# A change to a kernel

A Trainium2 kernel in raw Bass. Each change is traced through the code before it is run; then its result is given, and at the end why.

## The inputs

From the reference program:

~~~python
kernel_name = 'mk_dlrm_tower_d1_rec_r8_9c14e2'
~~~

The reference program's inputs, by name, type and shape:

~~~text
r_dense_t: float32 [2048, 256]
ids: int32 [2048, 26]
tbl_0: float32 [1250, 64]
tbl_1: float32 [1000, 64]
tbl_2: float32 [12500, 64]
tbl_3: float32 [1250, 64]
tbl_4: float32 [125000, 64]
tbl_5: float32 [125000, 64]
tbl_6: float32 [125000, 64]
tbl_7: float32 [1000, 64]
tbl_8: float32 [12500, 64]
tbl_9: float32 [1000, 64]
tbl_10: float32 [1250, 64]
tbl_11: float32 [1250, 64]
tbl_12: float32 [12500, 64]
tbl_13: float32 [12500, 64]
tbl_14: float32 [1250, 64]
tbl_15: float32 [12500, 64]
tbl_16: float32 [12500, 64]
tbl_17: float32 [1250, 64]
tbl_18: float32 [1250, 64]
tbl_19: float32 [1250, 64]
tbl_20: float32 [1250, 64]
tbl_21: float32 [1250, 64]
tbl_22: float32 [1250, 64]
tbl_23: float32 [1250, 64]
tbl_24: float32 [1000, 64]
tbl_25: float32 [12500, 64]
W_top1: float32 [768, 512]
b_top1: float32 [512]
W_top2: float32 [512, 256]
b_top2: float32 [256]
W_top3: float32 [256, 1]
L0_rec_Wd: float32 [128, 256]
L0_rec_gd: float32 [128]
L0_rec_bd: float32 [128]
L0_rec_Ws: float32 [128, 64]
L0_rec_gs: float32 [128]
L0_rec_bs: float32 [128]
L0_rec_Wsi: float32 [32, 26]
L0_rec_gsi: float32 [32]
L0_rec_bsi: float32 [32]
L0_rec_Wl: float32 [512, 528]
L0_rec_gl: float32 [512]
L0_rec_bl: float32 [512]
~~~

## The kernel

This version passes the check below. Parts that the changes do not touch are left out, as marked.

~~~python
from contextlib import ExitStack
import numpy as np
import concourse.bass as bass
from concourse import mybir
F32 = mybir.dt.float32
I32 = mybir.dt.int32
ALU = mybir.AluOpType
ACT = mybir.ActivationFunctionType
AX_X = mybir.AxisListType.X
P = 128
B = 2048
N_SP, D = 26, 64
D_DENSE = 256
E = 128
PROJ = 32
MAXD, USED = 512, 384
H1, H2 = 512, 256
EPS = 1e-5
PIECE = 2048
TILE = 128
TILES = B // TILE
BLK = TILE // 2
CHUNKS = BLK * N_SP // P
GROUPS = [range(0, 4), range(4, 7), range(7, 10), range(10, 13)]
BANK = 512
SPB = BANK // PROJ
MIX_BANKS = BLK // SPB
HALF = P // 2
SPH = SPB // 2
QUAD = 4
ONE, X, Y0 = 0, 1, 2
STEPS = 5
BLOCKS = 7
ITEMS = BLOCKS * STEPS
PAD = Y0 + PROJ
QUADS = TILE // QUAD
PLACES = [(0, 0), (33, 4), (65, 8), (97, 14), (115, 19), (89, 24), (61, 29)]
SUM_X_ROW, CONST_ROW = 32, 64
ZBANKS = 4
BANKS = MIX_BANKS
QUARTERS = BANKS * TILES
TAIL = QUARTERS - BANKS
ZQUADS = SPB * 2 // QUAD
Z_MOVES = len(PLACES) * 16
Z_OUT = 1 * 16
COLS = [("gd", 1), ("bd", 1), ("gsi_p", 1), ("bsi_p", 1), ("gsi_q", STEPS), ("bsi_q", STEPS), ("gl", 3), ("bl", 3),
        ("b1", 4), ("b2", 2)]
def chunk_windows():
    out, at = [], 0
    for c in range(CHUNKS):
        first, last = c * HALF // N_SP, (c * HALF + HALF - 1) // N_SP
        while first <= last:
            bank = first // SPH
            end = min(last + 1, (bank + 1) * SPH)
            out.append((c, first, end - first, bank, at))
            at += end - first
            first = end
    return out, at
def block_rows(k):
    return PLACES[k][0], PROJ - PLACES[k][1]
def group_of(c):
    return next(g for g, chunks in enumerate(GROUPS) if c in chunks)
WINDOWS, WIN_COLS = chunk_windows()
def tower(nc, io):
    with ExitStack() as ctx:
        def sb(name, shape, dt=F32):
            return ctx.enter_context(nc.sbuf_tensor(name, shape, dt))
        def sem(name):
            return ctx.enter_context(nc.semaphore(name))
        bank_b, bank_c, bank_d = (
            ctx.enter_context(nc.psum_tensor(f"bank_{n}", [P, BANK], F32)) for n in "bcd")
        bank_aw = ctx.enter_context(nc.psum_tensor("bank_aw", [P, 2, BANK], F32))
        bank_z = ctx.enter_context(nc.psum_tensor("bank_z", [P, 3, BANK], F32))
        bank_a = bank_aw[:, 0, :]
        ident = sb("ident", [P, P])
        ones = sb("ones", [P, P])
        eps = sb("eps", [P, 1])
        ids_based = sb("ids_based", [P, (TILES + 1) * 2 * CHUNKS], I32)
        row_base, ids_all = ids_based[:, 0:2 * CHUNKS], ids_based[:, 2 * CHUNKS:]
        ws_t = sb("ws_t", [P, E])
        gs_row = sb("gs_row", [P, E])
# ... lines 82 to 94 left out
        w2 = sb("w2", [P, 4, H2])
        w3 = sb("w3", [P, 2])
        means = sb("means", [P, 160])
        warm = sb("warm", [P, 1])
        col = {}
        at = 0
        for name, n in COLS:
            col[name] = cols[:, at:at + n]
            at += n
        dense_t = sb("dense_t", [P, 2, B])
        x_t = sb("x_t", [P, B])
        sum_x = sb("sum_x", [P, B])
        rows = [sb(f"rows{i}", [P, CHUNKS, 2 * D]) for i in range(2)]
        rows_t = sb("rows_t", [P, CHUNKS, P])
        scaled = sb("scaled", [P, CHUNKS, 2 * D])
        row_var = sb("row_var", [P, 2 * CHUNKS])
        row_std = sb("row_std", [P, 2 * CHUNKS])
        row_r = sb("row_r", [P, 2 * CHUNKS])
        mixed = sb("mixed", [P, 2, BANK])
        y = sb("y", [P, 2, 2, BANK])
        y_sq = sb("y_sq", [P, 2, 2, BANK])
        y_var = sb("y_var", [P, MIX_BANKS, 2 * SPB])
        y_std = sb("y_std", [P, MIX_BANKS, 2 * SPB])
        r_vec = sb("r_vec", [P, QUADS, QUAD, ITEMS])
        zs = sb("zs", [P, BLOCKS, QUADS, STEPS])
        zd = sb("zd", [P, TILE, STEPS])
        l_sq = sb("l_sq", [P, MAXD])
        l_var = sb("l_var", [P, 1])
        l_std = sb("l_std", [P, 1])
        l_r = sb("l_r", [P, 1])
        z_row = sb("z_row", [P, USED])
        z_t = sb("z_t", [P, 3, TILE])
        h1 = sb("h1", [P, 4, TILE])
        h2 = sb("h2", [P, 2, TILE])
        x_row = [sb(f"x_row{i}", [P, 4, E]) for i in range(2)]
        x_var = sb("x_var", [P, TILES])
        x_std = sb("x_std", [P, TILES])
        x_r = sb("x_r", [P, TILES])
        out_row = sb("out_row", [1, B])
        s_ids, s_small, s_wsi, s_wl, s_dense, s_top = (
            sem(n) for n in ("ids_loaded", "small_loaded", "wsi_loaded", "wl_loaded", "dense_loaded", "top_loaded"))
        gathered = [[sem(f"gathered_{parity}_{g}") for g in range(len(GROUPS))] for parity in ("even", "odd")]
        ids_ready = sem("ids_ready")
        prep = sem("prep")
        pe_prep = sem("pe_prep")
        act_prep = sem("act_prep")
        fold_done = sem("fold_done")
        wl_scaled = sem("wl_scaled")
        wl_centred = sem("wl_centred")
        sum_x_done = sem("sum_x_done")
        sum_x_kept = sem("sum_x_kept")
        x_squared = sem("x_squared")
        turned = sem("turned")
        turned_kept = sem("turned_kept")
        gram_done = sem("gram_done")
        quad_done = sem("quad_done")
        var_done = sem("var_done")
        rstd_done = sem("rstd_done")
        rows_scaled = sem("rows_scaled")
        row_std_done = sem("row_std_done")
        mix_done = sem("mix_done")
# ... lines 156 to 181 left out
        bank_m = bank_a
        bank_t = bank_g = bank_z[:, 0, :]
        bank_i = bank_z[:, 1, :]
        y_r = bank_i[:, ZQUADS * ITEMS:ZQUADS * ITEMS + 2 * SPB]
# ... lines 186 to 188 left out
        bank_m2 = bank_aw[:, :, BANK // 2:]
        bank_lin = [bank_l] * (TILES - 2) + [bank_t] * 2
        bank_h1 = [bank_d] * (TILES - 2) + [bank_l, bank_m]
        bank_h2 = [bank_d] * (TILES - 1) + [bank_b]
        bank_o = [bank_d] * (TILES - 1) + [bank_c]
        zx = nc.dram_tensor("zx", (QUAD, PROJ, BLOCKS, QUADS, STEPS), F32, kind="Internal").ap()
        prep_at = {}
        def move_in(engine, k, moved):
            row, n = block_rows(k)
            lowest = PLACES[k][1]
            engine.dma_start(zd[row:row + n, :, :].rearrange("r (j g) i -> r j (g i)", j=QUAD),
                             zx[:, lowest:PROJ, k, :, :].rearrange("j p g i -> p j (g i)")).then_inc(moved, 16)
        block = ctx.enter_context(nc.Block())
        @block.vector
        def _(dve):
            count = [0]
            def step(ins, name=None):
                count[0] += 1
                ins.then_inc(prep, 1)
                if name:
                    assert name not in prep_at
                    prep_at[name] = count[0]
                dve.wait_ge(prep, count[0])
            v = nc.vector
            def add_row_base(first, end):
                v.tensor_tensor(ids_all[:, 2 * CHUNKS * first:2 * CHUNKS * end].rearrange("p (t n) -> p t n", t=end - first),
                                ids_all[:, 2 * CHUNKS * first:2 * CHUNKS * end].rearrange("p (t n) -> p t n", t=end - first),
                                row_base.rearrange("p (o n) -> p o n", o=1).broadcast_to([P, end - first, 2 * CHUNKS]),
                                ALU.add).then_inc(ids_ready, 1)
            dve.wait_ge(s_ids, 16)
            add_row_base(0, 1)
            add_row_base(1, TILES)
            step(v.memset(eps[:], EPS))
            step(v.memset(ones[:], 1.0), "constants")
            dve.wait_ge(s_small, 16 * 7)
            step(v.tensor_reduce(means[:, 0:1], ws_t[:], AX_X, ALU.add))
            step(v.tensor_scalar(means[:, 0:1], means[:, 0:1], -1.0 / E, None, ALU.mult))
            step(v.tensor_scalar(ws_t[:], ws_t[:], means[:, 0:1], None, ALU.add), "ws_centred")
            step(v.memset(gram[:], 0.0))
            step(v.tensor_tensor(gs_row[:], ws_t[:], gs_row[:], ALU.mult))
            dve.wait_ge(pe_prep, 1)
            step(v.tensor_copy(ws_e[:], bank_a[:, 0:P]), "ws_e")
            step(v.tensor_reduce(means[0:N_SP, 0:1], wsi_n[:], AX_X, ALU.add))
            step(v.tensor_scalar(means[0:N_SP, 0:1], means[0:N_SP, 0:1], -1.0 / PROJ, None, ALU.mult))
            step(v.tensor_scalar(wsi_n[:], wsi_n[:], means[0:N_SP, 0:1], None, ALU.add), "wsi_n")
            step(v.tensor_reduce(means[:, 0:2], wd_t[:], AX_X, ALU.add))
            step(v.tensor_scalar(means[:, 0:2], means[:, 0:2], -1.0 / E, None, ALU.mult))
            for i in range(2):
                step(v.tensor_scalar(wd_t[:, i, :], wd_t[:, i, :], means[:, i:i + 1], None, ALU.add),
                     "wd_centred" if i else None)
            dve.wait_ge(pe_prep, 2)
            for blk in range(2):
                half = slice(blk * D, (blk + 1) * D)
                step(v.tensor_scalar(gram[half, half], bank_b[half, half], 1.0 / E, None, ALU.mult),
                     "gram" if blk else None)
            dve.wait_ge(pe_prep, 3)
            step(v.tensor_copy(y_bias[:], bank_c[:, 0:PROJ]), "y_bias")
# ... lines 246 to 250 left out
            m = means[:, 0:WIN_COLS]
            step(v.tensor_reduce(m, wsi_b[:], AX_X, ALU.add))
            step(v.tensor_scalar(m, m, -1.0 / PROJ, None, ALU.mult))
            step(v.tensor_tensor(wsi_b[:], wsi_b[:],
                                 m.rearrange("p (w o) -> p w o", o=1).broadcast_to([P, WIN_COLS, PROJ]), ALU.add), "wsi_b")
            def scale_x(j):
                four = slice(4 * j, 4 * j + 4)
                dve.wait_ge(act_prep, j + 1)
                step(v.reciprocal(x_r[:, four], x_std[:, four]))
                if j >= 2:
                    dve.wait_ge(pe_prep, 8 + j - 2)
                step(v.tensor_tensor(x_row[j % 2][:], bank_four[j].rearrange("b (t e) -> b t e", t=4),
                                     x_r[:, four].rearrange("b (t o) -> b t o", o=1).broadcast_to([P, 4, E]),
                                     ALU.mult), f"x_row{j}")
            def finish_x(j):
                dve.wait_ge(pe_prep, 8 + j)
                step(v.tensor_scalar(x_t[:, j * BANK:(j + 1) * BANK], bank_d[:], col["gd"], col["bd"],
                                     ALU.mult, ALU.add), "end" if j == 3 else f"x{j}")
            def fold_weights():
                dve.wait_ge(s_wl, 16 * 3)
                bq = col["bsi_q"].rearrange("p (t o) -> p t o", o=1)
                fw = fold_w[:, :, 0:64]
                step(v.tensor_tensor(fw, mask_a[:].rearrange("p (o n) -> p o n", o=1).broadcast_to([P, STEPS, 64]),
                                     bq.broadcast_to([P, STEPS, 64]), ALU.mult))
                step(v.scalar_tensor_tensor(out=fw, in0=mask_b[:], scalar=col["bsi_p"], in1=fw, op0=ALU.mult,
                                            op1=ALU.add))
                step(v.tensor_scalar(fold_w[:, :, 64:65], bq, col["bsi_p"], float(E), ALU.mult, ALU.mult))
                step(v.tensor_scalar(col["gsi_q"], col["gsi_q"], col["gsi_p"], None, ALU.mult), "fold_w")
            def last_step_weights():
                dve.wait_ge(fold_done, 1)
                last = wl[:, 0, :]
                step(v.tensor_scalar(last, last, col["gsi_q"][:, 0:1], None, ALU.mult))
                step(v.tensor_scalar(wl[0:PROJ, 0, :], bank_l[0:PROJ, :], col["gsi_p"][0:PROJ, :], None, ALU.mult))
            def last_step_mean():
                last = wl[:, 0, :]
                for row in (SUM_X_ROW, CONST_ROW):
                    step(v.tensor_copy(wl[row:row + 1, 0, :], bank_l[row:row + 1, :]))
                step(v.tensor_reduce(means[:, 0:1], last, AX_X, ALU.add))
            def linear_means():
                dve.wait_ge(wl_scaled, STEPS - 1)
                step(v.tensor_scalar(means[:, 0:STEPS], means[:, 0:STEPS], -1.0 / MAXD, None, ALU.mult), "wl_means")
            def square_form(k):
                t, q = divmod(k, BANKS)
                dve.wait_ge(gram_done, k + 1)
                if t:
                    dve.wait_ge(mix_done, min(k - 2, BANKS * t))
                a, b = GROUPS[q][0], GROUPS[q][-1] + 1
                v.tensor_tensor(scaled[:, a:b, :], bank_g[:, 0:(b - a) * P].rearrange("p (c n) -> p c n", n=P),
                                rows[t % 2][:, a:b, :], ALU.mult).then_inc(quad_done, 1)
            def row_mean_square(k):
                t, q = divmod(k, BANKS)
                dve.wait_ge(quad_done, k + 1)
                if t:
                    dve.wait_ge(row_std_done, k - 3)
                a, b = GROUPS[q][0], GROUPS[q][-1] + 1
                v.tensor_reduce(row_var[:, 2 * a:2 * b], scaled[:, a:b, :].rearrange("p c (a d) -> p (c a) d", d=D),
                                AX_X, ALU.add).then_inc(var_done, 1)
            def row_reciprocal(k):
                t, q = divmod(k, BANKS)
                dve.wait_ge(row_std_done, k + 1)
                if t:
                    dve.wait_ge(rows_scaled, k - 3)
                a, b = GROUPS[q][0], GROUPS[q][-1] + 1
                v.reciprocal(row_r[:, 2 * a:2 * b], row_std[:, 2 * a:2 * b]).then_inc(rstd_done, 1)
            def scale_rows(k):
                t, q = divmod(k, BANKS)
                dve.wait_ge(rstd_done, k + 1)
                dve.wait_ge(var_done, k + 1)
                a, b = GROUPS[q][0], GROUPS[q][-1] + 1
                v.tensor_tensor(scaled[:, a:b, :].rearrange("p c (a d) -> p (c a) d", d=D),
                                rows[t % 2][:, a:b, :].rearrange("p c (a d) -> p (c a) d", d=D),
                                row_r[:, 2 * a:2 * b].rearrange("p (n o) -> p n o", o=1)
                                .broadcast_to([P, 2 * (b - a), D]), ALU.mult).then_inc(rows_scaled, 1)
            def keep_y(k, blk):
                dve.wait_ge(y_done, 2 * k + blk + 1)
                if k >= 2:
                    dve.wait_ge(y_squared, 2 * (k - 2) + blk + 1)
                    dve.wait_ge(r_ready, k - 1)
                v.tensor_tensor(
                    y[:, k % 2, blk, :].rearrange("e (s p) -> e s p", p=PROJ),
                    bank_y[blk][:].rearrange("e (s p) -> e s p", p=PROJ),
                    y_bias[:].rearrange("e (o p) -> e o p", o=1).broadcast_to([P, SPB, PROJ]),
                    ALU.add).then_inc(y_kept, 1)
            def y_mean_square(k):
                dve.wait_ge(y_squared, 2 * k + 2)
                if k >= BANKS:
                    dve.wait_ge(y_std_done, k - 3)
                v.tensor_reduce(y_var[:, k % BANKS, :], y_sq[:, k % 2, :, :].rearrange("e a (s p) -> e (a s) p", p=PROJ),
                                AX_X, ALU.add).then_inc(y_var_done, 1)
            def y_reciprocal(k):
                dve.wait_ge(y_std_done, k + 1)
                if k:
                    dve.wait_ge(zs_kept, k)
                    dve.wait_ge(r_ready, k)
                v.reciprocal(y_r, y_std[:, k % BANKS, :]).then_inc(y_r_done, 1)
            def y_scale(k, blk):
# ... lines 347 to 351 left out
                ins = v.tensor_tensor(
                    r_vec[:, quad:quad + SPB // QUAD, :, Y0:PAD],
                    y[:, k % 2, blk, :].rearrange("e (g s p) -> e g s p", g=SPB // QUAD, p=PROJ),
                    y_r[:, blk * SPB:(blk + 1) * SPB].rearrange("e (g s o) -> e g s o", s=QUAD, o=1)
                    .broadcast_to([P, SPB // QUAD, QUAD, PROJ]), ALU.mult)
                if blk:
                    ins.then_inc(r_ready, 1)
            def y_mean_square_block(k, blk):
                dve.wait_ge(y_squared, 2 * k + blk + 1)
                dve.wait_ge(y_std_done, k - 3)
                v.tensor_reduce(y_var[:, k % BANKS, blk * SPB:(blk + 1) * SPB],
                                y_sq[:, k % 2, blk, :].rearrange("e (s p) -> e s p", p=PROJ),
                                AX_X, ALU.add).then_inc(y_var_done, 1)
            def y_reciprocal_block(k, blk):
                dve.wait_ge(y_std_done, k + blk + 1)
                dve.wait_ge(zs_kept, k)
                part = slice(blk * SPB, (blk + 1) * SPB)
                v.reciprocal(y_r[:, part], y_std[:, k % BANKS, part]).then_inc(y_r_done, 1)
            def linear_reciprocal(t):
                dve.wait_ge(l_std_done, t + 1)
                if t:
                    dve.wait_ge(z_scaled, t)
                v.reciprocal(l_r[:], l_std[:]).then_inc(l_r_done, 1)
# ... lines 375 to 382 left out
            for w in range(QUARTERS):
                tile, q = divmod(w, BANKS)
                new, ahead, old = True, w + 1 < QUARTERS, w >= 1
                if old:
# ... lines 387 to 389 left out
                    y_scale(w - 1, 1)
                if q == 3 and 1 <= tile < TILES - 1:
                    linear_reciprocal(tile - 1)
                if ahead:
# ... lines 394 to 412 left out
                if w == 4:
                    last_step_mean()
                    linear_means()
            end = QUARTERS - 1
            y_mean_square_block(end, 0)
            y_mean_square_block(end, 1)
            for blk in range(2):
                y_reciprocal_block(end, blk)
                dve.wait_ge(y_r_done, end + blk + 1)
                y_scale(end, blk)
            linear_reciprocal(TILES - 2)
            linear_reciprocal(TILES - 1)
        @block.sync
        def _(sp):
            sp.dma_start(ids_based[:], io["ids_based"]).then_inc(s_ids, 16)
            for dst, src in ((ws_t, "ws_t"), (gs_row, "gs_row"), (ident, "ident"), (cols, "cols"),
                             (wd_t, "wd_t"), (wsi_n, "wsi_n"), (bs_row, "bs_row")):
                sp.dma_start(dst[:], io[src]).then_inc(s_small, 16)
            sp.dma_start(dense_t[:], io["dense_t"], max_dma_last_dim=PIECE).then_inc(s_dense, 16)
            sp.dma_start(wsi_b[:], io["wsi_b"], max_dma_last_dim=PIECE).then_inc(s_wsi, 16)
            for dst, src in ((wl, "wl"), (mask_a, "mask_a"), (mask_b, "mask_b")):
                sp.dma_start(dst[:], io[src], max_dma_last_dim=PIECE).then_inc(s_wl, 16)
            for dst, src in ((w1, "w1"), (w2, "w2"), (w3, "w3")):
                sp.dma_start(dst[:], io[src], max_dma_last_dim=PIECE).then_inc(s_top, 16)
            sp.wait_ge(prep, prep_at["zd"])
            for t in range(TILES - 1):
                sp.wait_ge(zs_kept, BANKS * (t + 1))
                if t:
                    sp.wait_ge(z_moved, Z_MOVES * t)
                sp.dma_start(zx.rearrange("j p k g i -> (j p) k g i"), zs[:]).then_inc(z_out, 16)
                sp.wait_ge(z_out, Z_OUT * (t + 1))
                if t:
                    sp.wait_ge(l_done, t)
                for k in range(BLOCKS):
                    move_in(sp, k, z_moved)
            sp.wait_ge(z_moved, Z_MOVES * (TILES - 1))
            for first, end in ((0, 3 * ZQUADS), (3 * ZQUADS, QUADS)):
                sp.wait_ge(zs_kept, BANKS * (TILES - 1) + end // ZQUADS)
                sp.dma_start(zx.rearrange("j p k g i -> (j p) k g i")[:, :, first:end, :], zs[:, :, first:end, :])\
                    .then_inc(z_out, 16)
            sp.wait_ge(z_out, Z_OUT * (TILES + 1))
            sp.wait_ge(l_done, TILES - 1)
            for k in range(2, BLOCKS):
                move_in(sp, k, z_moved)
            for first, end in ((0, TILES - 1), (TILES - 1, TILES)):
                sp.wait_ge(out_kept, end)
                sp.dma_start(io["out"].rearrange("b o -> o b")[:, first * TILE:end * TILE],
                             out_row[:, first * TILE:end * TILE]).then_inc(stored, 16)
            sp.wait_ge(stored, 32)
        @block.gpsimd
        def _(pool):
            def gather(k):
                t, q = divmod(k, BANKS)
                if k == 0:
                    pool.wait_ge(ids_ready, 1)
                if k == 1:
                    pool.wait_ge(ids_ready, 2)
                if t >= 2:
                    pool.wait_ge(rows_scaled, k - 2 * BANKS + 1)
                for c in GROUPS[q]:
                    for blk in range(2):
                        n = t * 2 * CHUNKS + 2 * c + blk
                        nc.gpsimd.indirect_dma_start(
                            rows[t % 2][:, c, D * blk:D * (blk + 1)], None, io["table"],
                            bass.IndirectOffsetOnAxis(ap=ids_all[:, n:n + 1], axis=0)).then_inc(gathered[t % 2][q], 16)
            for k in range(QUARTERS):
                gather(k)
            pool.wait_ge(z_out, Z_OUT * (TILES + 1))
            pool.wait_ge(l_done, TILES - 1)
            for k in range(2):
                move_in(nc.gpsimd, k, z_moved_last)
        @block.tensor
        def _(pe):
            pe.wait_ge(s_small, 16 * 7)
            pe.wait_ge(prep, prep_at["ws_centred"])
            pe.transpose(bank_a[:, 0:P], ws_t[:], ident[:]).then_inc(pe_prep, 1)
            pe.wait_ge(prep, prep_at["ws_e"])
            pe.matmul(bank_b[:, 0:P], ws_e[:], ws_e[:], start=True, stop=True).then_inc(pe_prep, 1)
# ... lines 491 to 494 left out
            def dense_product(j):
                for n in range(4):
                    first = (4 * j + n) * TILE
                    for i in range(2):
                        mm = pe.matmul(bank_four[j][:, n * E:(n + 1) * E], dense_t[:, i, first:first + TILE], wd_t[:, i, :],
                                       start=(i == 0), stop=(i == 1))
                mm.then_inc(pe_prep, 1)
            def turn_x(j):
                pe.wait_ge(prep, prep_at[f"x_row{j}"])
                if j:
                    pe.wait_ge(prep, prep_at[f"x{j - 1}"])
                for n in range(4):
                    mm = pe.transpose(bank_d[:, n * TILE:(n + 1) * TILE], x_row[j % 2][:, n, :], ident[:])
                mm.then_inc(pe_prep, 1)
            def fold():
                pe.wait_ge(prep, prep_at["fold_w"])
                for t in range(STEPS):
                    mm = pe.matmul(bank_l[0:65, :], fold_w[:, t, :], wl[:, t, :], start=(t == 0), stop=(t == STEPS - 1))
                mm.then_inc(fold_done, 1)
            def add_up_x(j):
                if j:
                    pe.wait_ge(sum_x_kept, j)
                else:
                    pe.wait_ge(prep, prep_at["end"])
                pe.matmul(bank_d[:], ones[:], x_t[:, j * BANK:(j + 1) * BANK], start=True, stop=True)\
                    .then_inc(sum_x_done, 1)
            def turn(k):
                t, q = divmod(k, BANKS)
                pe.wait_ge(gathered[t % 2][q], (t // 2 + 1) * (32 * len(GROUPS[q])))
                if k:
                    pe.wait_ge(quad_done, k)
                for n, c in enumerate(GROUPS[q]):
                    mm = pe.transpose(bank_t[:, n * P:(n + 1) * P], rows[t % 2][:, c, :], ident[:])
                mm.then_inc(turned, 1)
            def gram_product(k):
                pe.wait_ge(turned_kept, k + 1)
                for n, c in enumerate(GROUPS[k % BANKS]):
                    mm = pe.matmul(bank_g[:, n * P:(n + 1) * P], rows_t[:, c, :], gram[:], start=True, stop=True)
                mm.then_inc(gram_done, 1)
            def mix(k):
                q = k % BANKS
                if k == 0:
                    pe.wait_ge(prep, prep_at["wsi_b"])
                pe.wait_ge(rows_scaled, k + 1)
                if k:
                    pe.wait_ge(mix_kept, k)
                wins = [w for w in WINDOWS if w[3] == q]
                for n, (c, s0, num, _, w0) in enumerate(wins):
                    o = (s0 - q * SPH) * PROJ
                    for h in range(2):
                        half = slice(HALF * h, HALF * (h + 1))
                        mm = pe.matmul(bank_m2[:, h, o:o + num * PROJ], scaled[half, c, :], wsi_b[half, w0:w0 + num, :],
                                       start=(n == 0), stop=(n == len(wins) - 1), skip_group_check=True)
                mm.then_inc(mix_done, 1)
            def project(k):
                pe.wait_ge(mix_kept, k + 1)
                for blk in range(2):
                    half = slice(D * blk, D * (blk + 1))
                    if k:
                        pe.wait_ge(y_kept, 2 * (k - 1) + blk + 1)
                    else:
                        pe.wait_ge(prep, prep_at[f"x_row{blk}"])
                    pe.matmul(bank_y[blk][:], gs_row[half, :], mixed[half, k % 2, :], start=True, stop=True)\
                        .then_inc(y_done, 1)
            def interact(k):
                t, q = divmod(k, BANKS)
                if q == 0:
                    pe.wait_ge(x_placed, t + 1)
# ... lines 563 to 567 left out
                for n in range(ZQUADS):
                    for s in range(QUAD):
                        own = r_vec[:, ZQUADS * q + n, s, :]
                        mm = pe.matmul(bank_i[PROJ * s:PROJ * (s + 1), n * ITEMS:(n + 1) * ITEMS],
                                       own[:, Y0:PAD], own, start=True, stop=True)
                mm.then_inc(z_done, 1)
            def linear(t, steps):
                if steps[0] == 0:
# ... lines 576 to 581 left out
                    if t == TILES - 2:
                        pe.wait_ge(quad_done, QUARTERS)
                    if t:
                        pe.wait_ge(z_kept, t)
                    else:
                        pe.wait_ge(wl_centred, STEPS)
                for s in steps:
                    mm = pe.matmul(bank_lin[t], zd[:, :, s], wl[:, s, :], start=(s == 0), stop=(s == STEPS - 1))
                if steps[-1] == STEPS - 1:
                    mm.then_inc(l_done, 1)
            def turn_z(t):
                pe.wait_ge(z_scaled, t + 1)
                for c in range(3):
                    mm = pe.transpose(bank_lin[t][:, c * P:(c + 1) * P], z_row[:, c * P:(c + 1) * P], ident[:])
                mm.then_inc(z_turned, 1)
            def first_dense(t):
                if t == 0:
# ... lines 599 to 611 left out
            def first_layer(t, parts):
                if parts[0] == 0:
                    pe.wait_ge(z_kept, t + 1)
                for k in parts:
                    for c in range(3):
                        mm = pe.matmul(bank_h1[t][:, k * TILE:(k + 1) * TILE], w1[:, c, k * P:(k + 1) * P], z_t[:, c, :],
                                       start=False, stop=(c == 2), skip_group_check=True)
                if parts[-1] == 3:
                    mm.then_inc(h1_done, 1)
            def second_layer(t):
                if t == TILES - 2:
                    pe.wait_ge(out_kept, t)
                if t == TILES - 1:
                    pe.wait_ge(y_kept, 2 * QUARTERS)
                for c in range(4):
                    pe.wait_ge(h1_kept, 4 * t + c + 1)
                    for k in range(2):
                        mm = pe.matmul(bank_h2[t][:, k * TILE:(k + 1) * TILE], w2[:, c, k * P:(k + 1) * P], h1[:, c, :],
                                       start=(c + k == 0), stop=(c == 3), skip_group_check=True)
                mm.then_inc(h2_done, 1)
            def third_layer(t):
                for c in range(2):
                    if c == 0 and t < TILES - 1:
                        pe.wait_ge(h2_kept, 2 * t + 2)
                    if t == TILES - 1:
                        pe.wait_ge(h2_kept, 2 * t + c + 1)
                    mm = pe.matmul(bank_o[t][0:1, 0:TILE], w3[:, c:c + 1], h2[:, c, :], start=(c == 0), stop=(c == 1))
                mm.then_inc(out_done, 1)
            def upper(w):
                tile, q = divmod(w, BANKS)
                if q == 0 and tile >= 2:
                    first_layer(tile - 2, range(4))
                if q == 1 and tile >= 2:
                    second_layer(tile - 2)
                if q == 2:
                    if tile >= 2:
                        third_layer(tile - 2)
                    if tile >= 1:
                        linear(tile - 1, range(STEPS))
                if q == 3 and tile >= 1:
                    first_dense(tile - 1)
                    turn_z(tile - 1)
            def end():
                w, last = TAIL, TILES - 1
                turn(w + 1)
# ... lines 657 to 715 left out
        def _(act):
            act.wait_ge(prep, prep_at["constants"])
            nc.scalar.activation(warm[:], eps[:], ACT.Sqrt)
            def x_root(j):
                act.wait_ge(pe_prep, 4 + j)
                for n in range(4):
                    t = 4 * j + n
                    ins = nc.scalar.activation(y_sq[:, j // 2, j % 2, n * E:(n + 1) * E], bank_four[j][:, n * E:(n + 1) * E],
                                               ACT.Square, accum_out=x_var[:, t:t + 1])
                ins.then_inc(x_squared, 1)
                act.wait_ge(x_squared, j + 1)
                nc.scalar.activation(x_std[:, 4 * j:4 * j + 4], x_var[:, 4 * j:4 * j + 4], ACT.Sqrt, bias=eps[:],
                                     scale=1.0 / E).then_inc(act_prep, 1)
            def keep_sum_x(j):
                act.wait_ge(sum_x_done, j + 1)
                nc.scalar.copy(sum_x[SUM_X_ROW:SUM_X_ROW + 1, j * BANK:(j + 1) * BANK], bank_d[SUM_X_ROW:SUM_X_ROW + 1, :])\
                    .then_inc(sum_x_kept, 1)
            def scale_linear(steps):
                act.wait_ge(fold_done, 1)
                for t in steps:
                    nc.scalar.activation(wl[:, t, :], wl[:, t, :], ACT.Copy, scale=col["gsi_q"][:, t:t + 1],
                                         accum_out=means[:, t:t + 1]).then_inc(wl_scaled, 1)
            def centre_linear(steps):
                act.wait_ge(prep, prep_at["wl_means"])
                act.wait_ge(wl_scaled, STEPS - 1)
                for t in steps:
                    nc.scalar.activation(wl[:, t, :], wl[:, t, :], ACT.Identity, bias=means[:, t:t + 1])\
                        .then_inc(wl_centred, 1)
            def square(k, blk):
                act.wait_ge(y_kept, 2 * k + blk + 1)
                if k >= 2:
                    act.wait_ge(y_var_done, k - 1)
                nc.scalar.activation(y_sq[:, k % 2, blk, :], y[:, k % 2, blk, :], ACT.Square).then_inc(y_squared, 1)
            def y_root(k):
                act.wait_ge(y_var_done, k + 1)
                if k >= BANKS:
                    act.wait_ge(y_r_done, k - 3)
                nc.scalar.activation(y_std[:, k % BANKS, :], y_var[:, k % BANKS, :], ACT.Sqrt, bias=eps[:],
                                     scale=1.0 / PROJ).then_inc(y_std_done, 1)
            def y_root_block(k, blk):
                act.wait_ge(y_var_done, k + blk + 1)
                act.wait_ge(y_r_done, k - 3)
                part = slice(blk * SPB, (blk + 1) * SPB)
                nc.scalar.activation(y_std[:, k % BANKS, part], y_var[:, k % BANKS, part], ACT.Sqrt, bias=eps[:],
                                     scale=1.0 / PROJ).then_inc(y_std_done, 1)
            def keep_turned(k):
                act.wait_ge(turned, k + 1)
                if k >= BANKS:
                    act.wait_ge(gram_done, k - 3)
                cs = GROUPS[k % BANKS]
                nc.scalar.copy(rows_t[:, cs[0]:cs[-1] + 1, :],
                               bank_t[:, 0:len(cs) * P].rearrange("p (c n) -> p c n", n=P)).then_inc(turned_kept, 1)
            def row_root(k):
                act.wait_ge(var_done, k + 1)
                if k >= BANKS:
                    act.wait_ge(rstd_done, k - 3)
                a, b = GROUPS[k % BANKS][0], GROUPS[k % BANKS][-1] + 1
                nc.scalar.activation(row_std[:, 2 * a:2 * b], row_var[:, 2 * a:2 * b], ACT.Sqrt, bias=eps[:])\
                    .then_inc(row_std_done, 1)
            def keep_mixed(k):
                act.wait_ge(mix_done, k + 1)
                if k >= 2:
                    act.wait_ge(y_done, 2 * (k - 1))
                nc.scalar.copy(mixed[:, k % 2, :].rearrange("p (h n) -> p h n", h=2), bank_m2).then_inc(mix_kept, 1)
            def keep_z(k):
                t, q = divmod(k, BANKS)
                act.wait_ge(z_done, k + 1)
                if q == 0 and t:
                    act.wait_ge(z_out, Z_OUT * t)
                nc.scalar.copy(zs[:, :, ZQUADS * q:ZQUADS * (q + 1), :],
                               bank_i[:, 0:ZQUADS * ITEMS].rearrange("p (g k i) -> p k g i", g=ZQUADS, k=BLOCKS))\
                    .then_inc(zs_kept, 1)
            def place_x(t):
                if t:
                    act.wait_ge(z_done, BANKS * t)
                act.wait_ge(prep, prep_at["end" if t else "x0"])
                nc.scalar.copy(r_vec[:, :, :, X],
                               x_t[:, t * TILE:(t + 1) * TILE].rearrange("p (j g) -> p g j", j=QUAD)).then_inc(x_placed, 1)
            def place_sum_x(t):
                act.wait_ge(sum_x_kept, 4 if t else 1)
                if t:
                    act.wait_ge(l_done, t)
                nc.scalar.copy(zd[SUM_X_ROW:SUM_X_ROW + 1, :, 0],
                               sum_x[SUM_X_ROW:SUM_X_ROW + 1, t * TILE:(t + 1) * TILE]).then_inc(sumx_placed, 1)
            def linear_root(t):
                act.wait_ge(l_done, t + 1)
                nc.scalar.activation(l_sq[:], bank_lin[t], ACT.Square, accum_out=l_var[:]).then_inc(l_var_done, 1)
                act.wait_ge(l_var_done, t + 1)
                if t:
                    act.wait_ge(l_r_done, t)
                nc.scalar.activation(l_std[:], l_var[:], ACT.Sqrt, bias=eps[:], scale=1.0 / MAXD)\
                    .then_inc(l_std_done, 1)
            def scale_z(t):
                act.wait_ge(l_r_done, t + 1)
                if t:
                    act.wait_ge(z_turned, t)
                nc.scalar.activation(z_row[:], bank_lin[t][:, 0:USED], ACT.Copy, scale=l_r[:]).then_inc(z_scaled, 1)
            def keep_turned_z(t):
                act.wait_ge(z_turned, t + 1)
                if t:
                    act.wait_ge(h1_done, t)
                for c in range(3):
                    ins = nc.scalar.activation(z_t[:, c, :], bank_lin[t][:, c * P:(c + 1) * P], ACT.Identity,
                                               bias=col["bl"][:, c:c + 1], scale=col["gl"][:, c:c + 1])
                ins.then_inc(z_kept, 1)
            def relu_1(t):
                act.wait_ge(h1_done, t + 1)
                if t:
                    act.wait_ge(h2_done, t)
                for k in range(4):
                    nc.scalar.activation(h1[:, k, :], bank_h1[t][:, k * TILE:(k + 1) * TILE], ACT.Relu,
                                         bias=col["b1"][:, k:k + 1]).then_inc(h1_kept, 1)
            def relu_2(t):
                act.wait_ge(h2_done, t + 1)
                if t:
                    act.wait_ge(out_done, t)
                for k in range(2):
                    nc.scalar.activation(h2[:, k, :], bank_h2[t][:, k * TILE:(k + 1) * TILE], ACT.Relu,
                                         bias=col["b2"][:, k:k + 1]).then_inc(h2_kept, 1)
            def keep_out(t):
                act.wait_ge(out_done, t + 1)
                nc.scalar.copy(out_row[:, t * TILE:(t + 1) * TILE], bank_o[t][0:1, 0:TILE]).then_inc(out_kept, 1)
# ... lines 838 to 843 left out
            for w in range(TAIL):
                tile, q = divmod(w, BANKS)
                old = w >= 1
                if q == 0 and tile >= 2:
                    keep_turned_z(tile - 2)
                if q == 1 and tile >= 2:
                    relu_1(tile - 2)
                if q == 2 and tile >= 2:
                    relu_2(tile - 2)
                if q == 3 and tile >= 2:
                    keep_out(tile - 2)
                keep_turned(w + 1)
                if old:
                    y_root(w - 1)
                if q == 3 and tile >= 1:
                    linear_root(tile - 1)
                if 4 <= w < 8:
                    keep_sum_x(w - 4)
                keep_mixed(w)
                if q == 3 and tile >= 1:
                    scale_z(tile - 1)
                if q == 1 and tile >= 1:
                    place_sum_x(tile - 1)
                row_root(w + 1)
# ... lines 868 to 928 left out
            relu_2(last)
            keep_out(last)
def column(a, n=1):
    return np.asarray(a).reshape(n, P).T
def laid_out(x):
    f32 = np.float32
    tables = [np.asarray(x[f"tbl_{f}"]) for f in range(N_SP)]
    first_row = np.cumsum([0] + [t.shape[0] for t in tables])[:-1]
    feature = np.tile((np.arange(CHUNKS * HALF) % N_SP).reshape(CHUNKS, HALF), (1, 2))
    ids = np.asarray(x["ids"]).reshape(TILES, QUAD, QUADS, N_SP).transpose(0, 2, 1, 3)
    ids = ids.reshape(TILES, MIX_BANKS, 2, 2, SPH, N_SP).transpose(0, 2, 3, 1, 4, 5)
    ids = ids.reshape(TILES, 2, 2, CHUNKS, HALF).transpose(2, 4, 0, 3, 1)
    wsi = np.asarray(x["L0_rec_Wsi"])
    wsi_b = np.zeros((P, WIN_COLS, PROJ), f32)
    for c, s0, k, bank, w0 in WINDOWS:
        for r in range(HALF):
            s, n = divmod(c * HALF + r, N_SP)
            if s0 <= s < s0 + k:
                wsi_b[r, w0 + s - s0] = wsi_b[HALF + r, w0 + s - s0] = wsi[:, n]
    lin = np.asarray(x["L0_rec_Wl"])
    gsi, bsi = np.asarray(x["L0_rec_gsi"]), np.asarray(x["L0_rec_bsi"])
    wl = np.zeros((P, STEPS, MAXD), f32)
    gsi_q = np.ones((P, STEPS), f32)
    bsi_q = np.zeros((P, STEPS), f32)
    mask_a = np.zeros((P, 64), f32)
# ... lines 954 to 956 left out
    for k, (_, lowest) in enumerate(PLACES):
        row, n = block_rows(k)
        for r in range(n):
            p = lowest + r
            gsi_p[row + r], bsi_p[row + r] = gsi[p], bsi[p]
            mask_a[row + r, p] = 1.0
            for i in range(STEPS):
                item = STEPS * k + i
                if item == X:
                    wl[row + r, i] = lin[:, (p + 1) * p // 2]
                    mask_b[row + r, i, SUM_X_ROW] = 1.0
                elif Y0 <= item < PAD:
                    q = item - Y0
                    gsi_q[row + r, i] = gsi[q]
                    bsi_q[row + r, i] = bsi[q]
                    mask_b[row + r, i, q] = 1.0
                    if p > q:
                        wl[row + r, i] = lin[:, (p + 1) * p // 2 + q + 1]
    cols = {
        "gd": column(x["L0_rec_gd"]), "bd": column(x["L0_rec_bd"]),
        "gsi_p": gsi_p, "bsi_p": bsi_p,
        "gsi_q": gsi_q, "bsi_q": bsi_q,
        "gl": column(np.asarray(x["L0_rec_gl"])[:USED], 3), "bl": column(np.asarray(x["L0_rec_bl"])[:USED], 3),
        "b1": column(x["b_top1"], 4), "b2": column(x["b_top2"], 2),
    }
    top1 = np.asarray(x["W_top1"])
    top1 = np.concatenate([top1[:USED], top1[MAXD:]])
    dense_t = np.asarray(x["r_dense_t"]).T
    ws = np.asarray(x["L0_rec_Ws"])
    arrays = {
        "table": np.concatenate(tables),
        "ids_based": np.concatenate([np.repeat(first_row[feature].T, 2, axis=1).astype(np.int32), ids.reshape(P, -1)],
                                    axis=1),
        "ident": np.eye(P, dtype=f32),
        "ws_t": np.concatenate([ws.T, ws.T]),
        "gs_row": np.broadcast_to(np.asarray(x["L0_rec_gs"]), (P, E)),
        "bs_row": np.broadcast_to(np.asarray(x["L0_rec_bs"]), (N_SP, E)),
        "wsi_n": wsi.T, "wsi_b": wsi_b, "wl": wl, "mask_a": mask_a, "mask_b": mask_b,
        "wd_t": np.asarray(x["L0_rec_Wd"]).T.reshape(2, P, E).transpose(1, 0, 2),
        "dense_t": dense_t.reshape(2, P, B).transpose(1, 0, 2),
        "cols": np.concatenate([cols[name] for name, _ in COLS], axis=1),
        "w1": top1.reshape(5, P, H1).transpose(1, 0, 2),
        "w2": np.asarray(x["W_top2"]).reshape(4, P, H2).transpose(1, 0, 2),
        "w3": column(x["W_top3"], 2),
    }
    return {name: np.ascontiguousarray(a) for name, a in arrays.items()}
def kernel(**inputs):
    import concourse.bacc as bacc
    from concourse.bass_utils import run_bass_kernel_spmd
    nc = bacc.Bacc("TRN2", target_bir_lowering=False, num_devices=1)
    arrays = laid_out(inputs)
    io = {name: nc.dram_tensor(f"in_{name}", a.shape, mybir.dt.from_np(a.dtype), kind="ExternalInput").ap()
          for name, a in arrays.items()}
    io["out"] = nc.dram_tensor("out", (B, 1), F32, kind="ExternalOutput").ap()
    tower(nc, io)
    r = run_bass_kernel_spmd(nc, [{f"in_{name}": a for name, a in arrays.items()}], core_ids=[0])
    return r.results[0]["out"]
~~~

## The check

Each version is built for the chip and then run in the instruction-level simulator with its race detector on. The run must end, and the outputs must be finite and agree with the reference within bounds. A version can fail by a data race, a semaphore race, a deadlock, NaN or inf, wrong values, a read of memory that it has not written, or a refusal by the build. The simulator fills memory that was never written with NaN and refuses most reads of bytes that still belong to an earlier tile. The race detector takes semaphore waits and drains, with what follows from them, as order. Queue order serves between TensorE's matmuls and transposes, except in the row-tile case below; on another engine it does not order a compute instruction's write after an earlier compute instruction's read, whatever the distance. It also counts as data races, when nothing orders them, two engines on one PSUM bank and 32-partition quadrant, reads included; two matmuls from different row tiles of one tiling mode into one bank and quadrant; and two Pool instructions in which different Q7 cores both read or both write the same 16 partitions, the cores being counted from each operand's start partition. A wait on an engine's compute instruction covers its earlier compute instructions. Most reads of SBUF or PSUM bytes last written under another tensor's name are refused, padding included.

## Change 1, to the kernel above

~~~diff
--- before.py
+++ after.py
@@ -40,6 +40,13 @@
 BANKS = MIX_BANKS
 QUARTERS = BANKS * TILES
 TAIL = QUARTERS - BANKS
+ROWS_KEPT = 4
+OWN_TILES = (3, 6, 9, 12, 15)
+OWN_CHUNK, OWN_BLK = CHUNKS - 1, 1
+OWN = P * len(OWN_TILES)
+OWN_FIRST, OWN_PART, OWN_BETWEEN = 44, 44, 4
+def gathers_of(t, q):
+    return [(c, blk) for c in GROUPS[q] for blk in range(2) if t not in OWN_TILES or (c, blk) != (OWN_CHUNK, OWN_BLK)]
 ZQUADS = SPB * 2 // QUAD
 Z_MOVES = len(PLACES) * 16
 Z_OUT = 1 * 16
@@ -104,7 +111,8 @@
         dense_t = sb("dense_t", [P, 2, B])
         x_t = sb("x_t", [P, B])
         sum_x = sb("sum_x", [P, B])
-        rows = [sb(f"rows{i}", [P, CHUNKS, 2 * D]) for i in range(2)]
+        rows = [sb(f"rows{i}", [P, CHUNKS, 2 * D]) for i in range(ROWS_KEPT)]
+        own_ids = sb("own_ids", [1, 2, OWN], I32)
         rows_t = sb("rows_t", [P, CHUNKS, P])
         scaled = sb("scaled", [P, CHUNKS, 2 * D])
         row_var = sb("row_var", [P, 2 * CHUNKS])
@@ -131,10 +139,13 @@
         x_std = sb("x_std", [P, TILES])
         x_r = sb("x_r", [P, TILES])
         out_row = sb("out_row", [1, B])
+        s_own = sem("own_loaded")
         s_ids, s_small, s_wsi, s_wl, s_dense, s_top = (
             sem(n) for n in ("ids_loaded", "small_loaded", "wsi_loaded", "wl_loaded", "dense_loaded", "top_loaded"))
         gathered = [[sem(f"gathered_{parity}_{g}") for g in range(len(GROUPS))] for parity in ("even", "odd")]
         ids_ready = sem("ids_ready")
+        own_ready = sem("own_ready")
+        own_landed = [sem(f"own_landed_{t}") for t in OWN_TILES]
         prep = sem("prep")
         pe_prep = sem("pe_prep")
         act_prep = sem("act_prep")
@@ -218,6 +229,8 @@
             dve.wait_ge(s_ids, 16)
             add_row_base(0, 1)
             add_row_base(1, TILES)
+            dve.wait_ge(s_own, 16)
+            v.tensor_tensor(own_ids[:, 1, :], own_ids[:, 1, :], own_ids[:, 0, :], ALU.add).then_inc(own_ready, 1)
             step(v.memset(eps[:], EPS))
             step(v.memset(ones[:], 1.0), "constants")
             dve.wait_ge(s_small, 16 * 7)
@@ -296,7 +309,7 @@
                     dve.wait_ge(mix_done, min(k - 2, BANKS * t))
                 a, b = GROUPS[q][0], GROUPS[q][-1] + 1
                 v.tensor_tensor(scaled[:, a:b, :], bank_g[:, 0:(b - a) * P].rearrange("p (c n) -> p c n", n=P),
-                                rows[t % 2][:, a:b, :], ALU.mult).then_inc(quad_done, 1)
+                                rows[t % ROWS_KEPT][:, a:b, :], ALU.mult).then_inc(quad_done, 1)
             def row_mean_square(k):
                 t, q = divmod(k, BANKS)
                 dve.wait_ge(quad_done, k + 1)
@@ -318,7 +331,7 @@
                 dve.wait_ge(var_done, k + 1)
                 a, b = GROUPS[q][0], GROUPS[q][-1] + 1
                 v.tensor_tensor(scaled[:, a:b, :].rearrange("p c (a d) -> p (c a) d", d=D),
-                                rows[t % 2][:, a:b, :].rearrange("p c (a d) -> p (c a) d", d=D),
+                                rows[t % ROWS_KEPT][:, a:b, :].rearrange("p c (a d) -> p (c a) d", d=D),
                                 row_r[:, 2 * a:2 * b].rearrange("p (n o) -> p n o", o=1)
                                 .broadcast_to([P, 2 * (b - a), D]), ALU.mult).then_inc(rows_scaled, 1)
             def keep_y(k, blk):
@@ -425,6 +438,7 @@
         @block.sync
         def _(sp):
             sp.dma_start(ids_based[:], io["ids_based"]).then_inc(s_ids, 16)
+            sp.dma_start(own_ids[:], io["own_ids"]).then_inc(s_own, 16)
             for dst, src in ((ws_t, "ws_t"), (gs_row, "gs_row"), (ident, "ident"), (cols, "cols"),
                              (wd_t, "wd_t"), (wsi_n, "wsi_n"), (bs_row, "bs_row")):
                 sp.dma_start(dst[:], io[src]).then_inc(s_small, 16)
@@ -434,17 +448,36 @@
                 sp.dma_start(dst[:], io[src], max_dma_last_dim=PIECE).then_inc(s_wl, 16)
             for dst, src in ((w1, "w1"), (w2, "w2"), (w3, "w3")):
                 sp.dma_start(dst[:], io[src], max_dma_last_dim=PIECE).then_inc(s_top, 16)
+            def fetch(first, end):
+                end = min(end, OWN)
+                for at in range(first, end, 4):
+                    if at == 0:
+                        sp.wait_ge(own_ready, 1)
+                    if at % P == 0 and OWN_TILES[at // P] >= ROWS_KEPT:
+                        sp.wait_ge(rows_scaled, BANKS * (OWN_TILES[at // P] - ROWS_KEPT + 1))
+                    _, numbers = nc.values_load_multi_w_load_instructions(
+                        own_ids[0:1, 1, at:at + 4], engines=(mybir.EngineType.SP,), min_val=0, max_val=io["table"].shape[0] - 1,
+                        skip_runtime_bounds_check_because="a row number of a table of that many rows, by the inputs' kind")
+                    for n in range(4):
+                        g, p = divmod(at + n, P)
+                        t = OWN_TILES[g]
+                        sp.dma_start(rows[t % ROWS_KEPT][p:p + 1, OWN_CHUNK, D * OWN_BLK:D * (OWN_BLK + 1)],
+                                     io["table"][bass.DynSlice(numbers[n], 1), :]).then_inc(own_landed[g], 16)
             sp.wait_ge(prep, prep_at["zd"])
+            fetch(0, OWN_FIRST)
             for t in range(TILES - 1):
                 sp.wait_ge(zs_kept, BANKS * (t + 1))
                 if t:
                     sp.wait_ge(z_moved, Z_MOVES * t)
                 sp.dma_start(zx.rearrange("j p k g i -> (j p) k g i"), zs[:]).then_inc(z_out, 16)
+                at = OWN_FIRST + OWN_PART * t
+                fetch(at, at + OWN_BETWEEN)
                 sp.wait_ge(z_out, Z_OUT * (t + 1))
                 if t:
                     sp.wait_ge(l_done, t)
                 for k in range(BLOCKS):
                     move_in(sp, k, z_moved)
+                fetch(at + OWN_BETWEEN, at + OWN_PART)
             sp.wait_ge(z_moved, Z_MOVES * (TILES - 1))
             for first, end in ((0, 3 * ZQUADS), (3 * ZQUADS, QUADS)):
                 sp.wait_ge(zs_kept, BANKS * (TILES - 1) + end // ZQUADS)
@@ -469,12 +502,11 @@
                     pool.wait_ge(ids_ready, 2)
                 if t >= 2:
                     pool.wait_ge(rows_scaled, k - 2 * BANKS + 1)
-                for c in GROUPS[q]:
-                    for blk in range(2):
-                        n = t * 2 * CHUNKS + 2 * c + blk
-                        nc.gpsimd.indirect_dma_start(
-                            rows[t % 2][:, c, D * blk:D * (blk + 1)], None, io["table"],
-                            bass.IndirectOffsetOnAxis(ap=ids_all[:, n:n + 1], axis=0)).then_inc(gathered[t % 2][q], 16)
+                for c, blk in gathers_of(t, q):
+                    n = t * 2 * CHUNKS + 2 * c + blk
+                    nc.gpsimd.indirect_dma_start(
+                        rows[t % ROWS_KEPT][:, c, D * blk:D * (blk + 1)], None, io["table"],
+                        bass.IndirectOffsetOnAxis(ap=ids_all[:, n:n + 1], axis=0)).then_inc(gathered[t % 2][q], 16)
             for k in range(QUARTERS):
                 gather(k)
             pool.wait_ge(z_out, Z_OUT * (TILES + 1))
@@ -520,11 +552,13 @@
                     .then_inc(sum_x_done, 1)
             def turn(k):
                 t, q = divmod(k, BANKS)
-                pe.wait_ge(gathered[t % 2][q], (t // 2 + 1) * (32 * len(GROUPS[q])))
+                pe.wait_ge(gathered[t % 2][q], 16 * sum(len(gathers_of(s, q)) for s in range(t % 2, t + 1, 2)))
+                if t in OWN_TILES and q == BANKS - 1:
+                    pe.wait_ge(own_landed[OWN_TILES.index(t)], 16 * P)
                 if k:
                     pe.wait_ge(quad_done, k)
                 for n, c in enumerate(GROUPS[q]):
-                    mm = pe.transpose(bank_t[:, n * P:(n + 1) * P], rows[t % 2][:, c, :], ident[:])
+                    mm = pe.transpose(bank_t[:, n * P:(n + 1) * P], rows[t % ROWS_KEPT][:, c, :], ident[:])
                 mm.then_inc(turned, 1)
             def gram_product(k):
                 pe.wait_ge(turned_kept, k + 1)
@@ -938,6 +972,9 @@
     ids = np.asarray(x["ids"]).reshape(TILES, QUAD, QUADS, N_SP).transpose(0, 2, 1, 3)
     ids = ids.reshape(TILES, MIX_BANKS, 2, 2, SPH, N_SP).transpose(0, 2, 3, 1, 4, 5)
     ids = ids.reshape(TILES, 2, 2, CHUNKS, HALF).transpose(2, 4, 0, 3, 1)
+    own = [2 * CHUNKS * t + 2 * OWN_CHUNK + OWN_BLK for t in OWN_TILES]
+    own_base = np.repeat(first_row[feature].T, 2, axis=1)[:, 2 * OWN_CHUNK + OWN_BLK]
+    own_ids = np.stack([np.tile(own_base, len(OWN_TILES)), ids.reshape(P, -1)[:, own].T.reshape(-1)])[None]
     wsi = np.asarray(x["L0_rec_Wsi"])
     wsi_b = np.zeros((P, WIN_COLS, PROJ), f32)
     for c, s0, k, bank, w0 in WINDOWS:
@@ -987,6 +1024,7 @@
         "table": np.concatenate(tables),
         "ids_based": np.concatenate([np.repeat(first_row[feature].T, 2, axis=1).astype(np.int32), ids.reshape(P, -1)],
                                     axis=1),
+        "own_ids": own_ids.astype(np.int32),
         "ident": np.eye(P, dtype=f32),
         "ws_t": np.concatenate([ws.T, ws.T]),
         "gs_row": np.broadcast_to(np.asarray(x["L0_rec_gs"]), (P, E)),
~~~

### Trace

1. Hunks in order.
 - Constants: `ROWS_KEPT = 4`, own tiles 3, 6, 9, 12, 15, own column (chunk 12, blk 1), `OWN = 640`, split sizes 44/44/4, helper `gathers_of`.
 - SBUF: `rows` goes from 2 to 4 buffers; `own_ids` [1, 2, 640] I32 is new.
 - Semaphores: `s_own`, `own_ready`, five `own_landed`.
 - DVE: an add inside `own_ids`; `square_form` and `scale_rows` index `t % ROWS_KEPT`.
 - SP: a load of `own_ids`, and `fetch` at three kinds of place.
 - Pool: `gather` skips the own column and writes `rows[t % 4]`.
 - PE: `turn` has a new `gathered` count, a wait on `own_landed`, and `rows[t % 4]`.
 - Host: the `own_ids` array.

2. Space. `CHUNKS` = 64·26/128 = 13, so one `rows` buffer is 13·128·4 = 6656 bytes. Growth is 13312 + 5120 = 18432 bytes. Printed tensors plus the left-out ones sized from their uses (`wl` 10240, `w1` 10240, `wsi_b` 44·128 = 5632, smaller ones) come to about 186,000 bytes, against about 212,992 usable. The margin is over 20 KiB, so lines 82 to 94 are unlikely to change this. Seven more semaphores join roughly sixty, out of the 256 on the core, of which some are reserved.

3. Is `own_ids` laid out as the column it replaces? `ids` has axes (2, HALF, TILES, CHUNKS, 2), so column 26t + 2c + blk of `ids.reshape(P, -1)` matches the gather's `n`. With c = 12, blk = 1 this is 26t + 25. `[:, own].T.reshape(-1)` puts partition p of own tile g at 128g + p, which `divmod(at + n, P)` inverts. The base takes column 25 of the same repeated array and is tiled five times. `np.stack(...)[None]` has shape (1, 2, 640), equal to the destination. The values agree.

4. The add on DVE: `dve.wait_ge(s_own, 16)` follows one DMA that increments by 16. Input and output are the same bytes at the same offsets, on partition 0. The same sums are already formed in `add_row_base`. SP reads row 1 only after `sp.wait_ge(own_ready, 1)` in the first fetch, and nothing rewrites it. The load of `own_ids` is issued before any SP wait, so DVE cannot stall on it.

5. Does the fetch cover all 640 entries once? The prefix gives 0..43. Trip t gives 44+44t .. 47+44t, then 48+44t .. 87+44t. Trip 0 is 44..87, trip 7 is 352..395, trip 13 starts at 616 and `min(end, OWN)` stops it at 640; trip 14 starts at 660 and both ranges are empty. Every start is a multiple of 4, so 128, 256, 384 and 512 are hit exactly and the `at % P == 0` test fires. All five groups receive 128 DMAs, 2048 increments, equal to `16 * P`. Waiting for the complete total leaves no partial-completion ambiguity, which is the danger the Trainium skill (DMA: Bandwidth & Descriptors) gives for transfers sharing a semaphore.

6. Can SP overwrite a live row? Tile 3 is the first user of `rows[3]`. Tile 6 uses `rows[2]`, last held by tile 2, whose final scale is k = 11 and brings `rows_scaled` to 12; the wait is 4·(6−4+1) = 12. Tile 9 waits for 24 (tile 5 in `rows[1]`), tile 12 for 36 (tile 8 in `rows[0]`), tile 15 for 48 (tile 11 in `rows[3]`). Is the PE read also covered? `scale_rows` waits for `rstd_done`, through `row_std_done`, `var_done`, `quad_done`, `gram_done`, `turned_kept` and `turned`, so the transpose and both DVE reads are finished. The old gather write was awaited by that tile's `turn`.

7. Pool gathers: `t >= 2` waits for `rows_scaled >= k − 7`, the completion of tile t−2's quarter. The buffer's former user is t−4, so for the buffer this is stricter than needed. After own tile 3, tile 7's gather of k = 31 waits for 24, which is past tile 3's `turn` and so past its `own_landed` wait. SP and Pool write disjoint columns within one own tile.

8. The `gathered` counts. For q = 3 (chunks 10..12) a normal tile has 6 gathers, an own tile 5. Odd parity: t = 1 waits 96, t = 3 waits 96+80 = 176, t = 5 waits 272, each equal to increments posted by then. For q = 0, t = 3 waits 2·16·8 = 256, as before. Could tile t+2's increments fill tile t's count? Its gather waits until tile t's quarter is scaled, after `turn(k)`. No ambiguity arises.

9. Could SP block on `rows_scaled` while the work it needs sits behind it?
 - Trip 1: `fetch(92, 132)` reaches at = 128 and waits for 12. The out-DMA and the moves of trip 1 are issued before. Tile 2's scaling needs at most `linear(0)` and `linear(1)` done and `keep_z` passing `z_out` 32, all issued. Tile 3's entries 0..127 are issued ahead of this wait, so `turn(15)` can be met.
 - Trip 4: 268 is the next start; at = 256 lies in 224..263 and waits for 24. Tile 5 needs at most `z_out` 80 and the moves of trip 4, already issued. Entries up to 255 are issued.
 - Trip 7: at = 384 waits for 36; trip 10: at = 512 waits for 48. Both have the same shape, the wait being for tile t+1 in trip t.
 - Trip 13 ends the own rows after `zs_kept` 56, before tile 15's `turn(63)`.
 
 The short pre-move fetch starts at 44(t+1), never a multiple of 128 for t ≤ 14, so no `rows_scaled` wait stands in front of the moves. Parts of `end`, `interact` and `linear` are left out; the printed waits show no need for a later SP trip here.

10. Does the pre-move fetch disturb `zx` or `zs`? It touches neither; the `z_out`, `l_done` and `z_moved` waits keep their order and values.

11. The operands of the row DMA: destination `rows[...][p:p+1, 12, 64:128]` is [1, 64] float32, and the source is one table row through `DynSlice(numbers[n], 1)`, also [1, 64]. No cast or transpose is involved, so an SP queue suits it. The bound `shape[0] − 1` admits every row. The transfer uses few descriptors. The index load is in SP's stream ahead of the DMAs that use the registers. The Trainium skill does not say how many such values may be live; 640 short-lived ones leave allocation to the builder, an open risk.

12. Initial state: every column of `rows[2]` and `rows[3]` is written before `turn` reads it, by gathers for tile 2, and by gathers plus `fetch` for tile 3. No read precedes a write.

13. Weighing: no race, miscount, cycle or space overrun was found. The riskiest new access is the SP write of single rows into a reused buffer, closed by `sp.wait_ge(rows_scaled, BANKS * (OWN_TILES[at // P] - ROWS_KEPT + 1))` before it and by the full-count `own_landed` wait after it. What remains is builder treatment of the register loads. The forecast is that this version passes.

Verdict before the run: it passes the check (chance of passing: 84 in 100).

### Result

The version passed the check. It also gave the right result on a Trainium2 chip.

## Why change 1 passed

A near version deadlocked:

~~~text
DeadlockException: Deadlock detected!
simulate(): machine quiescent with 18 timeline(s) still parked — deadlock:
  Core 0: ACT waits for SP, SP waits for DVE, DVE waits for ACT.
  Core 0: ACT is stuck at I-14024 (TensorCopy, kernel.py:819): z_out (Sem153) is 112 and must be >= 128. SP I-5222 (DMACopy, kernel.py:472) would add 16, but comes 10 instructions after I-5195, where SP is stuck; 9 more instructions would add to it.
  Core 0: SP is stuck at I-5195 (TensorLoad, kernel.py:458): rows_scaled (Sem137) is 35 and must be >= 36. DVE I-1304 (TensorTensor, kernel.py:333) would add 1, but comes 17 instructions after I-1277, where DVE is stuck; 28 more instructions would add to it.
[cut]
~~~

From that version to this one:

~~~diff
--- before.py
+++ after.py
@@ -45,5 +45,5 @@
 OWN_CHUNK, OWN_BLK = CHUNKS - 1, 1
 OWN = P * len(OWN_TILES)
-OWN_FIRST, OWN_PART, OWN_BETWEEN = 80, 44, 4
+OWN_FIRST, OWN_PART, OWN_BETWEEN = 44, 44, 4
 def gathers_of(t, q):
     return [(c, blk) for c in GROUPS[q] for blk in range(2) if t not in OWN_TILES or (c, blk) != (OWN_CHUNK, OWN_BLK)]
~~~

The riskiest place is the wait inside `fetch`: `rows_scaled` of `BANKS * (OWN_TILES[at // P] - ROWS_KEPT + 1)`. SP also issues the `zx` writes that raise `z_out`, and `keep_z` needs `Z_OUT * t` of them at a tile's first quarter. By the code, a fetch in trip t may therefore wait for tile t+1 but not for tile t+2.

`OWN_FIRST = 44` keeps that. Trip t begins at 44 + 44t, so entries 128, 256, 384 and 512 fall in trips 1, 4, 7 and 10, after their moves. They wait for 12, 24, 36 and 48, the ends of tiles 2, 5, 8 and 11, each t+1.

With 80, trip 6 covers 344 to 387 and meets entry 384 one trip early. The message shows it: SP holds at `rows_scaled` 35 of 36, the last quarter of tile 8. ACT holds at `z_out` 112 of 128, the gate of tile 8's first `keep_z`; 112 is seven writes, trips 0 to 6, and the eighth is behind SP. DVE waits for ACT, likely in `y_mean_square` on `y_squared`; the part of the message shown gives only that DVE waits for ACT, not on which semaphore. Entries 128 and 256 still fell in trips 1 and 4 there, so they passed.

The trace in hindsight. Step 9 decided it: it places each `rows_scaled` wait in its trip and shows it asks only for tile t+1, behind that trip's write and moves. Its "268 is the next start" holds for the post-move fetch, 264 + 4; trip 5 itself begins at 44 + 220 = 264. Entry 256 lies in 224..263, behind trip 4's moves. Step 9 leaned on the unprinted parts of `end`, `interact` and `linear`, and the pass settles for the simulator that no later SP trip was needed. Step 11's doubt about many live register values is settled too: the build accepted the kernel, and the chip run gave the right result.

To carry over. When throttled transfers are added to a queue that also carries a pipeline's hand-off, compute for each split constant in which trip every blocking wait falls, and check that what it awaits needs no hand-off issued later on that queue.
